# A change to a kernel

A Trainium2 kernel in raw Bass. Each change is traced through the code before it is run; then its result is given, and at the end why.

## The inputs

From the reference program:

~~~python
kernel_name = 'mk_prb_d1_jaxref_r8_f0496d'
_drawn_inputs = setup_inputs
def setup_inputs(seed: int=0):
    np.random.seed(seed)
    _w = jnp.asarray
    def _L0_attn_setup():
        import jax, jax.numpy as jnp
        import numpy as np
        import math
        NUM_HEADS = 16
        def get_slopes(n):
            def pow2(n):
                start = 2 ** (-2 ** (-(math.log2(n) - 3)))
                return [start * start ** i for i in range(n)]
            if math.log2(n).is_integer():
                return pow2(n)
            c = 2 ** math.floor(math.log2(n))
            return pow2(c) + get_slopes(2 * c)[0::2][:n - c]
        key = jax.random.key(seed)
        ks = jax.random.split(key, 5)
        B, T, C = (2, 256, 128)
        return {'x': jax.random.normal(ks[0], (B, T, C), dtype=jnp.float32), 'W_qkv': jax.random.normal(ks[1], (C, 3 * C), dtype=jnp.float32) * 0.02, 'b_qkv': jax.random.normal(ks[2], (3 * C,), dtype=jnp.float32) * 0.02, 'W_proj': jax.random.normal(ks[3], (C, C), dtype=jnp.float32) * 0.02, 'b_proj': jax.random.normal(ks[4], (C,), dtype=jnp.float32) * 0.02}
    _L0_attn_in = _L0_attn_setup()
    def _L0_ffn_setup():
        import jax, jax.numpy as jnp
        import numpy as np
        B, S, D_MODEL, D_FF, E, R, TOP_K = (4, 256, 128, 512, 8, 16, 2)
        key = jax.random.key(seed)
        ks = jax.random.split(key, 9)
        sd = 1.0 / np.sqrt(D_MODEL)
        return {'hidden_states': jax.random.normal(ks[0], (B, S, D_MODEL), jnp.float32), 'wi': jax.random.normal(ks[1], (D_FF, D_MODEL), jnp.float32) * sd, 'bi': jax.random.normal(ks[2], (D_FF,), jnp.float32) * 0.01, 'wo': jax.random.normal(ks[3], (D_MODEL, D_FF), jnp.float32) * (1.0 / np.sqrt(D_FF)), 'bo': jax.random.normal(ks[4], (D_MODEL,), jnp.float32) * 0.01, 'lora_A': jax.random.normal(ks[5], (E, R, D_MODEL), jnp.float32) * sd, 'lora_B': jax.random.normal(ks[6], (E, D_FF, R), jnp.float32) * 0.02, 'gate_w': jax.random.normal(ks[7], (E, D_MODEL), jnp.float32) * sd, 'gate_b': jax.random.normal(ks[8], (E,), jnp.float32) * 0.01}
    _L0_ffn_in = _L0_ffn_setup()
    _d = {'L0_attn_x': _L0_attn_in['x'], 'L0_attn_W_qkv': _L0_attn_in['W_qkv'], 'L0_attn_b_qkv': _L0_attn_in['b_qkv'], 'L0_attn_W_proj': _L0_attn_in['W_proj'], 'L0_attn_b_proj': _L0_attn_in['b_proj'], 'L0_ffn_wi': _L0_ffn_in['wi'], 'L0_ffn_bi': _L0_ffn_in['bi'], 'L0_ffn_wo': _L0_ffn_in['wo'], 'L0_ffn_bo': _L0_ffn_in['bo'], 'L0_ffn_lora_A': _L0_ffn_in['lora_A'], 'L0_ffn_lora_B': _L0_ffn_in['lora_B'], 'L0_ffn_gate_w': _L0_ffn_in['gate_w'], 'L0_ffn_gate_b': _L0_ffn_in['gate_b']}
    _x0 = _d['L0_attn_x']
    _d['L0_attn_x'] = jax.random.normal(jax.random.fold_in(jax.random.key(seed), 1), (4, 1024, 128), dtype=_x0.dtype)
    del _x0
    return _d
def setup_inputs(seed=0):
    import zlib
    import numpy as np
    out = dict(_drawn_inputs(seed))
    spreads = {}
    factors = {'L0_attn_W_qkv': 8.0,
     'L0_attn_b_qkv': 8.0,
     'L0_attn_W_proj': 8.0,
     'L0_attn_b_proj': 3.608,
     'L0_ffn_bi': 8.0,
     'L0_ffn_bo': 6.361,
     'L0_ffn_gate_b': 26.795}
    for name, (base, spread) in spreads.items():
        noise = np.random.default_rng([zlib.crc32(name.encode()), seed]).standard_normal(out[name].shape)
        drawn = base * np.exp(spread * noise) if base else spread * noise
        out[name] = jnp.asarray(drawn.astype(out[name].dtype))
    for name, factor in factors.items():
        out[name] = (out[name] * factor).astype(out[name].dtype)
    return out
~~~

## The kernel

This version passes the check below. Parts that the changes do not touch are left out, as marked.

~~~python
from contextlib import ExitStack
import numpy as np
import concourse.bass as bass
from concourse import mybir
F32 = mybir.dt.float32
BF16 = mybir.dt.bfloat16
ALU = mybir.AluOpType
ACT = mybir.ActivationFunctionType
AX_X = mybir.AxisListType.X
P = 128
B, T, C, H, D = 4, 1024, 128, 16, 8
E, R, F = 8, 16, 512
NT = T // P
TILES = B * NT
CT = 4
CHUNK = CT * P
CHUNKS = TILES // CT
PAIRS = H // 2
UNITS = B * PAIRS
COMBOS_Q = (0, 0, 1, 1, 0, 2)
COMBOS_K = (0, 1, 0, 1, 2, 0)
NC = len(COMBOS_Q)
QK = NC * D
MX = 3
BR = 12
MAIN = 2 * (QK + MX)
ALL = MAIN + 2 * BR
STEP = 32
RING = 3
PROBS = 8
LAG = 2
VP = 32
EPS = 1e-5
SCALE = 1.0 / float(np.sqrt(D))
BV, BP, BO, GB = 0, C, 2 * C, 3 * C
BQ, BK, BI = 0, 1, 2
XV, XA, XG = 0, C, 2 * C
XW = 2 * C + E
def wait(eng, sem, value):
    if isinstance(value, int) and value <= 0:
        return
    eng.wait_ge(sem, value)
def chunks(body, eng, ends=1):
    for c in range(ends):
        body(c, c % 2)
    with eng.Fori(0, CHUNKS // 2 - ends) as t:
        for k in range(ends, ends + 2):
            body(t * 2 + k, k % 2)
    for c in range(CHUNKS - ends, CHUNKS):
        body(c, c % 2)
def build(nc, x, w_q, w_k, w_x, w_i, w_b, w_o, w_p, bias_rows, bias_cols, ident_in, iota_in,
          q_rows, k_rows, const_rows, factors, out):
    with ExitStack() as ctx:
        def sb(name, shape, dt=F32):
            return ctx.enter_context(nc.sbuf_tensor(name, shape, dt))
        def sem(name):
            return ctx.enter_context(nc.semaphore(name))
        q_parts = nc.dram_tensor("q_parts", (UNITS, 2, NC, D, T), BF16, kind="Internal").ap()
        k_parts = nc.dram_tensor("k_parts", (UNITS, 2, NC, D, T), BF16, kind="Internal").ap()
# ... lines 60 to 66 left out
        wp = sb("wp", [P, C])
        k_stage = sb("k_stage", [P, RING, 2, 2, T], BF16)
        psum = ctx.enter_context(nc.psum_tensor("psum", [P, 8, 512], F32))
        with ExitStack() as ph:
            def tmp(name, shape, dt=F32):
                return ph.enter_context(nc.sbuf_tensor(name, shape, dt))
# ... lines 73 to 102 left out
            W_LOADS = 11
            with nc.Block() as block:
                x_v = x.rearrange("b (n p) d -> b p n d", p=P)
                @block.sync
                def _(sp):
                    for b in range(B):
                        sp.dma_start(acc[:, b * NT:(b + 1) * NT, :], x_v[b]).then_inc(s_x[b], 16)
                    for dst, src in ((wq, w_q), (wk, w_k), (wx, w_x), (wi, w_i), (wb, w_b), (wp, w_p),
                                     (brow, bias_rows), (bcol, bias_cols), (ident, ident_in)):
                        sp.dma_start(dst[:, :], src).then_inc(s_w, 16)
                    sp.dma_start(wo[:, :, :], w_o).then_inc(s_w, 16)
                    sp.dma_start(iota[:, :, :], iota_in).then_inc(s_w, 16)
                @block.gpsimd
                def _(pool):
                    nc.gpsimd.memset(k_stage[:, :, :, :, :], 0.0).then_inc(k_blank, 1)
                @block.vector
                def _(dve):
# ... lines 120 to 146 left out
                def _(act):
                    for n in range(TILES):
                        act.wait_ge(s_xc, n // NT + 1)
                        nc.scalar.activation(junk[:, n, :], xc[:, n, :], ACT.Square,
                                             accum_out=ssq[:, n:n + 1]).then_inc(s_ssq, 1)
                    act.wait_ge(s_chain, 1)
                    nc.scalar.activation(root[:, :], var[:, :], ACT.Sqrt).then_inc(s_root, 1)
            phase1(nc, ph, sem, psum, acc, values, brow, bcol, ident, xc, wq, wk, wx, wi, wb, wo, iota,
                   bqs, bo2, rstd, q_parts, k_parts)
        phase2(nc, sem, psum, values, heads_out, ident, ident_b, k_stage, k_blank, q_parts, k_parts,
               q_rows, k_rows, const_rows, factors)
        phase3(nc, sem, psum, acc, heads_out, ident, wp, out)
def phase1(nc, ph, sem, psum, acc, values, brow, bcol, ident, xc, wq, wk, wx, wi, wb, wo, iota,
           bqs, bo2, rstd, q_parts, k_parts):
    def tmp(name, shape, dt=F32):
        return ph.enter_context(nc.sbuf_tensor(name, shape, dt))
# ... lines 163 to 210 left out
    NF = F // P
    SWAPPED, SHIFTED = 12, 14
    PICK = 18
    with nc.Block() as block:
        @block.gpsimd
        def _(pool):
            def norm(c, par):
                wait(pool, xt_ready, c - 1)
                nc.gpsimd.tensor_tensor(
                    xn[:, par], xc[:, bass.ds(c * CT, CT), :],
                    rstd[:, bass.ds(c * CT, CT)].unsqueeze(2).to_broadcast([P, CT, C]), ALU.mult).then_inc(xn_ready, 1)
                nc.gpsimd.tensor_tensor(
                    acc[:, bass.ds(c * CT, CT), :], acc[:, bass.ds(c * CT, CT), :],
                    brow[:, BP:BP + C].unsqueeze(1).to_broadcast([P, CT, C]), ALU.add).then_inc(res_ready, 1)
# ... lines 225 to 241 left out
            def body(c, par):
                if not (isinstance(c, int) and c == CHUNKS - 1):
                    norm(c + 1, 1 - par)
                back(c, par)
            chunks(body, pool)
        @block.tensor
        def _(pe):
            def front(c, par):
                pe.wait_ge(xn_ready, c + 1)
                wait(pe, xt_copied, c)
                for n in range(CT):
                    last = nc.tensor.transpose(psum[:, 0, n * P:(n + 1) * P], xn[:, par, n], ident[:, :])
                last.then_inc(xt_ready, 1)
                pe.wait_ge(xt_copied, c + 1)
                for j, w in enumerate((wq, wk)):
                    wait(pe, qk_copied, 2 * c + j - 1)
                    nc.tensor.matmul(psum[:, 1 + j, :], w[:, :], xnT[:, par], start=True, stop=True).then_inc(qk_ready, 1)
                for n in range(CT):
                    wait(pe, vx_copied, c * CT + n - 1)
                    nc.tensor.matmul(psum[:, 3 + n % 2, 0:XW], xnT[:, par, n * P:(n + 1) * P], wx[:, :],
                                     start=True, stop=True).then_inc(vx_ready, 1)
            def back(c, par):
                for j in range(2):
# ... lines 265 to 269 left out
                    for n in range(CT):
                        last = nc.tensor.transpose(psum[:, 5, n * P:(n + 1) * P], masked[:, j, n], ident[:, :])
                    last.then_inc(mt_ready, 1)
                pe.wait_ge(mt_copied, 2 * c + 2)
                def first_expert(f):
                    wait(pe, in2_used, c * NF + f - 1)
                    fs = slice(f * P, (f + 1) * P)
                    nc.tensor.matmul(psum[:, 6 + f % 2, :], wi[:, fs], xnT[:, par], start=True, stop=False)
                    nc.tensor.matmul(psum[:, 6 + f % 2, :], wb[:, fs], maskedT[:, 0], start=False,
                                     stop=True).then_inc(in_ready, 1)
                def second_expert(f):
                    pe.wait_ge(in1_used, c * NF + f + 1)
                    fs = slice(f * P, (f + 1) * P)
                    nc.tensor.matmul(psum[:, 6 + f % 2, :], wb[:, fs], maskedT[:, 1], start=False, stop=True,
                                     skip_group_check=True).then_inc(in_ready, 1)
                for f in range(0, NF, 2):
                    first_expert(f)
# ... lines 287 to 290 left out
                for n in range(CT):
                    for f in range(NF):
                        last = nc.tensor.matmul(psum[:, 5, n * P:(n + 1) * P], hid[:, f, n * P:(n + 1) * P],
                                                wo[:, f], start=(f == 0), stop=(f == NF - 1))
                last.then_inc(y_ready, 1)
            front(0, 0)
            def body(c, par):
                if not (isinstance(c, int) and c == CHUNKS - 1):
                    front(c + 1, 1 - par)
                back(c, par)
            chunks(body, pe)
        @block.scalar
        def _(act):
            def front(c, par):
                act.wait_ge(xt_ready, c + 1)
                wait(act, y_ready, c - 1)
                nc.scalar.activation(xnT[:, par], psum[:, 0, :], ACT.Copy).then_inc(xt_copied, 1)
                for j, (bias, scale) in enumerate(((bqs[:, :], SCALE), (bcol[:, BK:BK + 1], 1.0))):
                    act.wait_ge(qk_ready, 2 * c + j + 1)
                    wait(act, split, 2 * c * 5 - 5 * (1 - j))
                    nc.scalar.activation(proj[:, j], psum[:, 1 + j, :], ACT.Identity, bias=bias,
                                         scale=scale).then_inc(qk_copied, 1)
            def gate(c):
                act.wait_ge(pick, c * PICK + SHIFTED)
                nc.scalar.activation(expd[:, :, :], shifted[:, :, :], ACT.Exp).then_inc(exps, 1)
                nc.scalar.activation(egap[:, :], gap[:, :], ACT.Exp).then_inc(exps, 1)
            def back(c, par):
                for j in range(2):
                    act.wait_ge(mt_ready, 2 * c + j + 1)
                    nc.scalar.activation(maskedT[:, j], psum[:, 5, :], ACT.Copy).then_inc(mt_copied, 1)
                if not (isinstance(c, int) and c == CHUNKS - 1):
                    gate(c + 1)
                for f in range(0, NF, 2):
# ... lines 324 to 334 left out
            def body(c, par):
                if not (isinstance(c, int) and c == CHUNKS - 1):
                    front(c + 1, 1 - par)
                back(c, par)
            chunks(body, act)
        @block.vector
        def _(dve):
# ... lines 342 to 367 left out
            def choose(c, par):
                step = [0]
                def link(ins):
                    ins.then_inc(pick, 1)
                    step[0] += 1
                    dve.wait_ge(pick, c * PICK + step[0])
                def wide(a):
                    return a.unsqueeze(2).to_broadcast([P, CT, E])
# ... lines 376 to 403 left out
            def back(c, par):
                wait(dve, y_chain, 2 * c)
                dve.wait_ge(y_ready, c + 1)
                nc.vector.tensor_tensor(outb[:, :, :], psum[:, 5, :].rearrange("p (n d) -> p n d", n=CT),
                                        bo2[:, :].unsqueeze(1).to_broadcast([P, CT, C]), ALU.add).then_inc(y_chain, 1)
                dve.wait_ge(y_chain, 2 * c + 1)
                dve.wait_ge(res_ready, c + 1)
                for n in range(CT):
                    tile = acc[:, bass.ds(c * CT + n, 1), :].rearrange("p o d -> p (o d)")
                    last = nc.vector.scalar_tensor_tensor(tile, outb[:, n], vsum[:, par, n:n + 1], tile,
                                                          ALU.mult, ALU.add)
                last.then_inc(y_chain, 1)
            front(0, 0)
            choose(0, 0)
            def body(c, par):
                if not (isinstance(c, int) and c == CHUNKS - 1):
                    front(c + 1, 1 - par)
                    choose(c + 1, 1 - par)
                back(c, par)
            chunks(body, dve)
            dve.wait_ge(y_chain, 2 * CHUNKS)
        @block.sync
        def _(sp):
            def store(c, par):
                for j, (dst, combos) in enumerate(((q_parts, COMBOS_Q), (k_parts, COMBOS_K))):
                    view = dst.rearrange("(b u) a c d t -> b c (u a) d t", b=B)
                    sp.wait_ge(split, 10 * c + 5 * j + 5)
                    for m, part in enumerate(combos):
                        sp.dma_start(
                            view[bass.ds(c // 2, 1), m, :, :, bass.ds((c % 2) * CHUNK, CHUNK)].rearrange(
                                "o g d t -> (o g) d t"),
                            parts[:, j, part]).then_inc(parts_out[j], 16)
            with sp.Fori(0, CHUNKS) as c:
                store(c, 0)
            for j in range(2):
                sp.wait_ge(parts_out[j], 16 * NC * CHUNKS)
def phase2(nc, sem, psum, values, heads_out, ident, ident_b, k_stage, k_blank, q_parts, k_parts,
           q_rows, k_rows, const_rows, factors):
    with ExitStack() as ph:
        def tmp(name, shape, dt=F32):
            return ph.enter_context(nc.sbuf_tensor(name, shape, dt))
        q_stage = tmp("q_stage", [P, RING, T], BF16)
        v_stage = tmp("v_stage", [P, RING, NT, 2, VP])
        probs = tmp("probs", [P, PROBS, 2, CHUNK])
        factor = tmp("factor", [P, RING, 2, P])
        negmax = tmp("negmax", [P, RING, 2, NT, 2])
        m_min = tmp("m_min", [P, 2, NT])
        m_rest = tmp("m_rest", [P, 2, 2, NT])
        m_pad = tmp("m_pad", [P, P], BF16)
        m_parts = m_pad[:, 0:6 * NT].rearrange("p (a k n) -> p a k n", a=2, k=3)
        nought = tmp("nought", [P, 2, NT])
        m_rows = tmp("m_rows", [2 * 3 * NT, P], BF16)
        y_cols = tmp("y_cols", [P, CHUNK])
        y_inv = tmp("y_inv", [P, CT, 4])
        fixed = sem("fixed_rows_staged")
        staged = [sem(f"unit_staged{r}") for r in range(RING)]
        v_zero = sem("v_stage_blank")
        v_staged = sem("v_staged")
        half_ready = sem("max_scores_in_psum")
        half_used = sem("half_maxima")
        m_ready = sem("maxima_ready")
        m_chain = sem("maxima_parts_chain")
        mt_ready = sem("maxima_t_in_psum")
        mt_copied = sem("maxima_t_copied")
        m_staged = [sem(f"maxima_staged{r}") for r in range(RING)]
        s_ready = sem("scores_in_psum")
        e_ready = sem("exponentials")
        d_ready = sem("diagonal_done")
        pv_done = sem("weighted_values")
        y_copied = sem("y_copied")
        yt_ready = sem("y_t_in_psum")
        y_inverse = sem("y_inverse")
        y_done = sem("y_normalised")
        LOADS = 7
        TILE_STEPS = 2 * NT
        HALVES = 2 * NT * 2
        M_STEPS = 5
        Y_BANK, T_BANK = 6, 7
        y_ps = psum[:, Y_BANK]
        misc = psum[:, T_BANK]
        def number(t, v):
            return t * RING + v
        def slot_of(v):
            return v % RING
        def fill(t, v):
            return t + (v // RING + 1)
        def beyond(t, v):
            return isinstance(t, int) and v >= UNITS
        def units(body, eng):
            body(0, 0)
            body(0, 1)
            with eng.Fori(0, (UNITS - 5) // RING) as t:
                for v in range(2, RING + 2):
                    body(t, v)
            for v in range(UNITS - 3, UNITS):
                body(0, v)
        with nc.Block() as block:
            @block.sync
            def _(sp):
                bits = const_rows.bitcast(BF16)
                q_bias, k_bias = q_rows.bitcast(BF16), k_rows.bitcast(BF16)
                def products(a):
                    return slice(a * QK, (a + 1) * QK)
                def most(a):
                    return slice(2 * QK + a * MX, 2 * QK + (a + 1) * MX)
                def bias(a):
                    return slice(MAIN + a * BR, MAIN + (a + 1) * BR)
                sp.wait_ge(k_blank, 1)
                for slot in range(RING):
                    for a in range(2):
                        sp.dma_start(q_stage[bias(a), slot], q_bias).then_inc(fixed, 16)
                        for form in range(2):
                            sp.dma_start(k_stage[most(a), slot, a, form], bits[0, 0:MX]).then_inc(fixed, 16)
                def stage(t, v):
                    u, slot = number(t, v), slot_of(v)
                    wait(sp, pv_done, (u - RING + 1) * NT)
                    sp.dma_start(factor[:, slot],
                                 factors[bass.ds(u % PAIRS, 1)].rearrange("o p a t -> (o p) a t")).then_inc(staged[slot], 16)
                    sp.dma_start(q_stage[0:2 * QK, slot],
                                 q_parts[bass.ds(u, 1)].rearrange("o a c d t -> (o a c d) t")).then_inc(staged[slot], 16)
                    sp.dma_start(q_stage[2 * QK:MAIN, slot], bits[1]).then_inc(staged[slot], 16)
                    for a in range(2):
                        sp.dma_start(
                            k_stage[products(a), slot, a],
                            k_parts[bass.ds(u, 1), a].rearrange("o c d t -> (o c d) t").unsqueeze(1).to_broadcast(
                                [QK, 2, T])).then_inc(staged[slot], 16)
                        sp.dma_start(
                            k_stage[bias(a), slot, a],
                            k_bias[bass.ds(u % PAIRS, 1), a].rearrange("o r f t -> (o r) f t")).then_inc(staged[slot], 16)
                def stage_maxima(t, v):
                    u, slot = number(t, v), slot_of(v)
                    wait(sp, mt_copied, u + 1)
                    sp.dma_start(q_stage[2 * QK:MAIN, slot, :], m_rows[:, :]).then_inc(m_staged[slot], 16)
                stage(0, 0)
                stage(0, 1)
                stage_maxima(0, 0)
                def body(t, v):
                    if not beyond(t, v + 2):
                        stage(t, v + 2)
                    if not beyond(t, v + 1):
                        stage_maxima(t, v + 1)
                units(body, sp)
            @block.gpsimd
            def _(pool):
                nc.gpsimd.memset(v_stage[:, :, :, :, :], 0.0).then_inc(v_zero, 1)
                pool.wait_ge(v_zero, 1)
                nc.gpsimd.memset(v_stage[:, :, :, :, D:D + 1], 1.0).then_inc(v_zero, 1)
                nc.gpsimd.memset(m_pad[:, :], 0.0).then_inc(v_zero, 1)
                nc.gpsimd.memset(nought[:, :, :], 0.0).then_inc(v_zero, 1)
                pool.wait_ge(v_zero, 4)
                def stage_values(t, v):
                    u, slot = number(t, v), slot_of(v)
                    wait(pool, pv_done, (u - RING + 1) * NT)
                    nc.gpsimd.tensor_copy(
                        v_stage[:, slot, :, :, 0:D].rearrange("p n a d -> p (n a) d"),
                        values[:, bass.ds(u, 1)].rearrange("p o n a d -> p (o n a) d")).then_inc(v_staged, 1)
                def maxima(t, v):
                    u, slot = number(t, v), slot_of(v)
                    k = [0]
                    def link(ins):
                        ins.then_inc(m_chain, 1)
                        k[0] += 1
                        wait(pool, m_chain, u * M_STEPS + k[0])
                    wait(pool, m_ready, u + 1)
                    wait(pool, mt_ready, u)
                    link(nc.gpsimd.tensor_tensor(m_parts[:, :, 0], m_min[:, :, :], nought[:, :, :], ALU.add))
                    link(nc.gpsimd.tensor_tensor(m_rest[:, 0], m_min[:, :, :], m_parts[:, :, 0], ALU.subtract))
                    link(nc.gpsimd.tensor_tensor(m_parts[:, :, 1], m_rest[:, 0], nought[:, :, :], ALU.add))
                    link(nc.gpsimd.tensor_tensor(m_rest[:, 1], m_rest[:, 0], m_parts[:, :, 1], ALU.subtract))
                    link(nc.gpsimd.tensor_tensor(m_parts[:, :, 2], m_rest[:, 1], nought[:, :, :], ALU.add))
                stage_values(0, 0)
                stage_values(0, 1)
                maxima(0, 0)
                def body(t, v):
                    u, slot = number(t, v), slot_of(v)
                    for i in range(NT):
                        c = i // CT
                        wait(pool, e_ready, u * TILE_STEPS + 2 * i + c + 1)
                        tile = probs[:, (2 * i + c) % PROBS, :, (i % CT) * P:(i % CT + 1) * P]
                        nc.gpsimd.tensor_tensor(
                            tile, tile,
                            factor[:, slot],
                            ALU.mult).then_inc(d_ready, 1)
                        if i == 1 and not beyond(t, v + 2):
                            stage_values(t, v + 2)
                        if i == NT // 2 and not beyond(t, v + 1):
                            maxima(t, v + 1)
                units(body, pool)
            @block.tensor
            def _(pe):
                def max_half(t, v, a, j, h):
                    u, slot = number(t, v), slot_of(v)
                    if j == 0 and a == 0 and h == 0:
                        pe.wait_ge(staged[slot], fill(t, v) * (LOADS * 16))
                    m = u * HALVES + (a * NT + j) * 2 + h
                    wait(pe, half_used, m - 1)
                    for s0, s1, form, rows in regions_by_keys(j, h):
                        ins = nc.tensor.matmul(
                            psum[:, 4 + h, s0 - h * 512:s1 - h * 512],
                            q_stage[0:rows, slot, j * P:(j + 1) * P],
                            k_stage[0:rows, slot, a, form, s0:s1], start=True, stop=True)
                    ins.then_inc(half_ready, 1)
                def scores(t, v, i, c):
                    u, slot = number(t, v), slot_of(v)
                    n = 2 * i + c
                    if n == 0:
                        pe.wait_ge(m_staged[slot], fill(t, v) * 16)
                    wait(pe, e_ready, u * TILE_STEPS + n - 1)
                    for t0, t1, form, rows in regions_by_queries(i, c):
                        for a in range(2):
                            ins = nc.tensor.matmul(
                                psum[:, 2 * c + a, t0 - c * 512:t1 - c * 512],
                                k_stage[0:rows, slot, a, form, i * P:(i + 1) * P],
                                q_stage[0:rows, slot, t0:t1], start=True, stop=True)
                    ins.then_inc(s_ready, 1)
                def weigh(t, v, i):
                    u, slot = number(t, v), slot_of(v)
                    if i == 0:
                        pe.wait_ge(v_staged, u + 1)
                        wait(pe, y_copied, u)
                    pe.wait_ge(e_ready, u * TILE_STEPS + 2 * i + 2)
                    pe.wait_ge(d_ready, u * NT + i + 1)
                    for a in range(2):
                        for c in range(2):
                            g = 32 * (2 * a + c)
                            ins = nc.tensor.matmul(y_ps[g:g + VP, :], v_stage[:, slot, i, a, :],
                                                   probs[:, (2 * i + c) % PROBS, a, :],
                                                   start=(i == 0), stop=(i == NT - 1))
                    ins.then_inc(pv_done, 1)
                def turn_y(t, v):
                    u = number(t, v)
                    pe.wait_ge(y_copied, u + 1)
                    wait(pe, y_done, 2 * u)
                    pe.wait_ge(mt_copied, UNITS if beyond(t, v + 1) else u + 2)
                    for q in range(CT):
                        ins = nc.tensor.transpose(misc[:, q * P:(q + 1) * P], y_cols[:, q * P:(q + 1) * P], ident[:, :])
                    ins.then_inc(yt_ready, 1)
                def turn_maxima(t, v):
                    u = number(t, v)
                    wait(pe, y_done, 2 * (u - 1))
                    pe.wait_ge(m_chain, (u + 1) * M_STEPS)
                    nc.tensor.transpose(misc.bitcast(BF16)[:, 0:P], m_pad[:, :],
                                        ident_b[:, :]).then_inc(mt_ready, 1)
                pe.wait_ge(fixed, 16 * RING * 6)
                for v, a in ((0, 0), (0, 1), (1, 0)):
                    for j in range(NT):
                        for h in range(2):
                            max_half(0, v, a, j, h)
                turn_maxima(0, 0)
                def body(t, v):
                    start = isinstance(t, int) and v == 0
                    for i in range(NT):
                        def max_part(k):
                            j, h = 2 * (i % CT) + k // 2, k % 2
                            if i < CT and not beyond(t, v + 1):
                                max_half(t, v + 1, 1, j, h)
                            if i >= CT and not beyond(t, v + 2):
                                max_half(t, v + 2, 0, j, h)
                        max_part(0)
                        scores(t, v, i, 0)
                        max_part(1)
                        scores(t, v, i, 1)
                        max_part(2)
                        if i >= LAG:
                            weigh(t, v, i - LAG)
                        elif not start:
                            weigh(t, v - 1, NT + i - LAG)
                        max_part(3)
                        if i == 4 and not start:
                            turn_y(t, v - 1)
                        if i == 6 and not beyond(t, v + 1):
                            turn_maxima(t, v + 1)
                units(body, pe)
                for i in range(NT - LAG, NT):
                    weigh(0, UNITS - 1, i)
                turn_y(0, UNITS - 1)
            @block.scalar
            def _(act):
                def copy_y(t, v):
                    u = number(t, v)
                    act.wait_ge(pv_done, (u + 1) * NT)
                    wait(act, yt_ready, u)
                    nc.scalar.activation(y_cols[:, :], y_ps, ACT.Copy).then_inc(y_copied, 1)
                def copy_maxima(t, v):
                    u = number(t, v)
                    act.wait_ge(mt_ready, u + 1)
                    if not (isinstance(t, int) and v == 0):
                        act.wait_ge(m_staged[slot_of(v - 1)], fill(t, v - 1) * 16)
                    nc.scalar.activation(m_rows[:, :], misc.bitcast(BF16)[0:48, 0:P], ACT.Copy).then_inc(mt_copied, 1)
                copy_maxima(0, 0)
                def body(t, v):
                    u = number(t, v)
                    for i in range(NT):
                        for c in range(2):
                            n = 2 * i + c
                            act.wait_ge(s_ready, u * TILE_STEPS + n + 1)
                            wait(act, pv_done, u * NT + i + 1 - PROBS // 2)
                            nc.scalar.activation(
                                probs[:, n % PROBS], psum[:, 2 * c:2 * c + 2, :], ACT.Exp).then_inc(e_ready, 1)
                        if i == 2 and not (isinstance(t, int) and v == 0):
                            copy_y(t, v - 1)
                        if i == 6 and not beyond(t, v + 1):
                            copy_maxima(t, v + 1)
                units(body, act)
                copy_y(0, UNITS - 1)
            @block.vector
            def _(dve):
                def reduce(t, v, a, j):
                    u, slot = number(t, v), slot_of(v)
                    for h in range(2):
                        dve.wait_ge(half_ready, u * HALVES + (a * NT + j) * 2 + h + 1)
                        nc.vector.tensor_reduce(negmax[:, slot, a, j, h:h + 1], psum[:, 4 + h, :], AX_X, ALU.max,
                                                negate=True).then_inc(half_used, 1)
                    if a == 1 and j == NT - 1:
                        dve.wait_ge(half_used, (u + 1) * HALVES)
                        wait(dve, m_chain, u * M_STEPS)
                        nc.vector.tensor_tensor(m_min[:, :, :], negmax[:, slot, :, :, 0], negmax[:, slot, :, :, 1],
                                                ALU.min).then_inc(m_ready, 1)
                def norm_y(t, v):
                    u = number(t, v)
                    wait(dve, y_done, 2 * u)
                    dve.wait_ge(yt_ready, u + 1)
                    grid = misc.rearrange("p (q g w) -> p q g w", q=CT, g=4)
                    nc.vector.reciprocal(y_inv[:, :, :], grid[:, :, :, D]).then_inc(y_inverse, 1)
                    dve.wait_ge(y_inverse, u + 1)
                    for a in range(2):
                        for c in range(2):
                            dst = heads_out[:, bass.ds(u, 1), c * CT:(c + 1) * CT, a * D:(a + 1) * D]
                            ins = nc.vector.tensor_tensor(
                                dst.rearrange("p o n d -> p (o n) d"), grid[:, :, 2 * a + c, 0:D],
                                y_inv[:, :, 2 * a + c].unsqueeze(2).to_broadcast([P, CT, D]), ALU.mult)
                        ins.then_inc(y_done, 1)
                for j in range(NT):
                    reduce(0, 0, 0, j)
                for j in range(NT):
                    reduce(0, 0, 1, j)
                for j in range(NT):
                    reduce(0, 1, 0, j)
                def body(t, v):
                    for i in range(NT):
                        for j in range(2 * (i % CT), 2 * (i % CT) + 2):
                            if i < CT and not beyond(t, v + 1):
                                reduce(t, v + 1, 1, j)
                            if i >= CT and not beyond(t, v + 2):
                                reduce(t, v + 2, 0, j)
                        if i == 4 and not (isinstance(t, int) and v == 0):
                            norm_y(t, v - 1)
                units(body, dve)
                norm_y(0, UNITS - 1)
                dve.wait_ge(y_done, 2 * UNITS)
def regions_by_keys(j, h):
    lo, hi = h * 512, h * 512 + 512
    spans = ((0, j * P, 1, ALL), (j * P, (j + 1) * P, 0, ALL), ((j + 1) * P, T, 0, MAIN))
    return [(max(lo, s0), min(hi, s1), form, rows) for s0, s1, form, rows in spans if max(lo, s0) < min(hi, s1)]
def regions_by_queries(i, c):
    lo, hi = c * 512, c * 512 + 512
    spans = ((0, i * P, 0, MAIN), (i * P, (i + 1) * P, 0, ALL), ((i + 1) * P, T, 1, ALL))
    return [(max(lo, t0), min(hi, t1), form, rows) for t0, t1, form, rows in spans if max(lo, t0) < min(hi, t1)]
def phase3(nc, sem, psum, acc, heads_out, ident, wp, out):
    with ExitStack() as ph:
        gathered = ph.enter_context(nc.sbuf_tensor("gathered", [P, 2, CT, C], F32))
        turned = ph.enter_context(nc.sbuf_tensor("turned", [P, 2, CHUNK], F32))
        g_ready = sem("gathered_ready")
        t_ready = sem("turned_in_psum")
        t_copied = sem("turned_copied")
        p_ready = sem("projected")
        p_added = sem("projection_added")
        stored = sem("stored")
        out_v = out.rearrange("b (n p) d -> p (b n) d", p=P)
        with nc.Block() as block:
            @block.gpsimd
            def _(pool):
                def body(c, par):
                    wait(pool, t_ready, c - 1)
                    nc.gpsimd.tensor_copy(
                        gathered[:, par].rearrange("p n (u w) -> p n u w", u=PAIRS),
                        heads_out[:, bass.ds((c // 2) * PAIRS, PAIRS), par * CT:(par + 1) * CT].rearrange(
                            "p u n w -> p n u w")).then_inc(g_ready, 1)
                chunks(body, pool, 2)
            @block.tensor
            def _(pe):
                def turn(c, par):
                    pe.wait_ge(g_ready, c + 1)
                    wait(pe, t_copied, c - 1)
                    for n in range(CT):
                        ins = nc.tensor.transpose(psum[:, par, n * P:(n + 1) * P], gathered[:, par, n], ident[:, :])
                    ins.then_inc(t_ready, 1)
                turn(0, 0)
                def body(c, par):
                    if not (isinstance(c, int) and c == CHUNKS - 1):
                        turn(c + 1, 1 - par)
                    pe.wait_ge(t_copied, c + 1)
                    wait(pe, p_added, c - 1)
                    for n in range(CT):
                        ins = nc.tensor.matmul(psum[:, 2 + par, n * P:(n + 1) * P], turned[:, par, n * P:(n + 1) * P],
                                               wp[:, :], start=True, stop=True)
                    ins.then_inc(p_ready, 1)
                chunks(body, pe, 2)
            @block.scalar
            def _(act):
                def body(c, par):
                    act.wait_ge(t_ready, c + 1)
                    wait(act, p_ready, c - 1)
                    nc.scalar.activation(turned[:, par], psum[:, par], ACT.Copy).then_inc(t_copied, 1)
                chunks(body, act, 2)
            @block.vector
            def _(dve):
                def body(c, par):
                    dve.wait_ge(p_ready, c + 1)
                    tiles = acc[:, bass.ds(c * CT, CT), :].rearrange("p n d -> p (n d)")
                    nc.vector.tensor_tensor(tiles, psum[:, 2 + par], tiles, ALU.add).then_inc(p_added, 1)
                chunks(body, dve, 2)
            @block.sync
            def _(sp):
                def body(c, par):
                    sp.wait_ge(p_added, c + 1)
                    sp.dma_start(out_v[:, bass.ds(c * CT, CT), :], acc[:, bass.ds(c * CT, CT), :]).then_inc(stored, 16)
                chunks(body, sp, 2)
                sp.wait_ge(stored, 16 * CHUNKS)
def rounded(v):
    bits = np.asarray(v, np.float32).view(np.uint32)
    return ((bits + 0x7FFF + ((bits >> 16) & 1)) & 0xFFFF0000).astype(np.uint32).view(np.float32)
def constants():
    def parts3(v):
        v = np.asarray(v, np.float32)
        a = rounded(v)
        b = rounded(v - a)
        return a, b, rounded(v - a - b)
    def bits(v):
        return (rounded(v).view(np.uint32) >> 16).astype(np.uint16)
    start = 2.0 ** (-2.0 ** (-(np.log2(H) - 3)))
    slopes = np.array([start * start ** i for i in range(H)]).astype(np.float32)
    pos = np.arange(T)
    lane = pos % P
    steps = range(1, P // STEP)
    q_rows = np.zeros((BR, T), np.float32)
    for m in steps:
        q_rows[m - 1] = lane >= m * STEP
    q_rows[3:6] = 1.0
    q_rows[6:9] = lane
    q_rows[9:12] = (pos // P - NT // 2) * P
    k_rows = np.zeros((H, BR, 2, T), np.float32)
    factors = np.zeros((P, H, P), np.float32)
    s_l, t_l = np.arange(P)[:, None], np.arange(P)[None, :]
    for h in range(H):
        step = rounded(slopes[h:h + 1] * np.float32(STEP))[0]
        for m in steps:
            k_rows[h, m - 1, 0] = np.where(lane < m * STEP, -step, 0.0)
        k_rows[h, 3:6, 1] = parts3(slopes[h] * (pos - T // 2).astype(np.float32))
        for p, part in enumerate(parts3(slopes[h:h + 1])):
            k_rows[h, 6 + p, 1] = -part[0]
            k_rows[h, 9 + p, 1] = -part[0]
        stairs = sum(((s_l < m * STEP) & (t_l >= m * STEP)).astype(np.float64) for m in steps)
        factors[:, h] = np.exp(float(slopes[h]) * np.minimum(s_l - t_l, 0) + float(step) * stairs)
    const_rows = np.stack([np.ones((2 * MX, T), np.float32), np.zeros((2 * MX, T), np.float32)])
    return dict(ident_in=np.eye(P, dtype=np.float32),
                iota_in=np.ascontiguousarray(np.broadcast_to(np.arange(E, dtype=np.float32), (P, CT, E))),
                q_rows=bits(q_rows), k_rows=bits(k_rows).reshape(PAIRS, 2, BR, 2, T),
                const_rows=bits(const_rows),
                factors=factors.reshape(P, PAIRS, 2, P).transpose(1, 0, 2, 3))
def kernel(L0_attn_x, L0_attn_W_qkv, L0_attn_b_qkv, L0_attn_W_proj, L0_attn_b_proj, L0_ffn_wi, L0_ffn_bi,
           L0_ffn_wo, L0_ffn_bo, L0_ffn_lora_A, L0_ffn_lora_B, L0_ffn_gate_w, L0_ffn_gate_b):
    import concourse.bacc as _bacc
    from concourse.bass_utils import run_bass_kernel_spmd as _run
    w_qkv, b_qkv = np.asarray(L0_attn_W_qkv), np.asarray(L0_attn_b_qkv)
    row = np.concatenate([b_qkv[2 * C:], np.asarray(L0_attn_b_proj), np.asarray(L0_ffn_bo),
                          np.asarray(L0_ffn_gate_b)])
    laid = dict(
        x=np.asarray(L0_attn_x),
        w_q=w_qkv[:, 0:C], w_k=w_qkv[:, C:2 * C],
        w_x=np.concatenate([w_qkv[:, 2 * C:], np.asarray(L0_ffn_lora_A).reshape(E * R, C).T,
                            np.asarray(L0_ffn_gate_w).T], axis=1),
        w_i=np.asarray(L0_ffn_wi).T,
        w_b=np.asarray(L0_ffn_lora_B).transpose(0, 2, 1).reshape(E * R, F),
        w_o=np.asarray(L0_ffn_wo).T.reshape(F // P, P, C).transpose(1, 0, 2),
        w_p=np.asarray(L0_attn_W_proj),
        bias_rows=np.broadcast_to(row, (P, row.shape[0])),
        bias_cols=np.concatenate([b_qkv[0:2 * C].reshape(2, C).T, np.asarray(L0_ffn_bi).reshape(F // P, P).T], axis=1),
    )
    laid.update(constants())
    nc = _bacc.Bacc("TRN2", target_bir_lowering=False, num_devices=1)
    arrays, args = {}, {}
    for name, a in laid.items():
        a = np.ascontiguousarray(a)
        arrays[f"in_{name}"] = a
        args[name] = nc.dram_tensor(f"in_{name}", a.shape, mybir.dt.from_np(a.dtype), kind="ExternalInput").ap()
    args["out"] = nc.dram_tensor("out", (B, T, C), F32, kind="ExternalOutput").ap()
    build(nc, **args)
    r = _run(nc, [arrays], core_ids=[0])
    return r.results[0]["out"]
~~~

## The check

Each version is built for the chip and then run in the instruction-level simulator with its race detector on. The run must end, and the outputs must be finite and agree with the reference within bounds. A version can fail by a data race, a semaphore race, a deadlock, NaN or inf, wrong values, a read of memory that it has not written, or a refusal by the build. The simulator fills memory that was never written with NaN and refuses most reads of bytes that still belong to an earlier tile.

## Change 1, to the kernel above

~~~diff
--- before.py
+++ after.py
@@ -603,19 +603,20 @@
                             q_stage[0:rows, slot, j * P:(j + 1) * P],
                             k_stage[0:rows, slot, a, form, s0:s1], start=True, stop=True)
                     ins.then_inc(half_ready, 1)
-                def scores(t, v, i, c):
+                def scores(t, v, i, c, a):
                     u, slot = number(t, v), slot_of(v)
                     n = 2 * i + c
-                    if n == 0:
+                    if n == 0 and a == 0:
                         pe.wait_ge(m_staged[slot], fill(t, v) * 16)
-                    wait(pe, e_ready, u * TILE_STEPS + n - 1)
+                    if a == 0:
+                        wait(pe, e_ready, u * TILE_STEPS + n - 1)
                     for t0, t1, form, rows in regions_by_queries(i, c):
-                        for a in range(2):
-                            ins = nc.tensor.matmul(
-                                psum[:, 2 * c + a, t0 - c * 512:t1 - c * 512],
-                                k_stage[0:rows, slot, a, form, i * P:(i + 1) * P],
-                                q_stage[0:rows, slot, t0:t1], start=True, stop=True)
-                    ins.then_inc(s_ready, 1)
+                        ins = nc.tensor.matmul(
+                            psum[:, 2 * c + a, t0 - c * 512:t1 - c * 512],
+                            k_stage[0:rows, slot, a, form, i * P:(i + 1) * P],
+                            q_stage[0:rows, slot, t0:t1], start=True, stop=True)
+                    if a == 1:
+                        ins.then_inc(s_ready, 1)
                 def weigh(t, v, i):
                     u, slot = number(t, v), slot_of(v)
                     if i == 0:
@@ -659,15 +660,17 @@
                                 max_half(t, v + 1, 1, j, h)
                             if i >= CT and not beyond(t, v + 2):
                                 max_half(t, v + 2, 0, j, h)
-                        max_part(0)
-                        scores(t, v, i, 0)
-                        max_part(1)
-                        scores(t, v, i, 1)
-                        max_part(2)
                         if i >= LAG:
                             weigh(t, v, i - LAG)
                         elif not start:
                             weigh(t, v - 1, NT + i - LAG)
+                        max_part(0)
+                        scores(t, v, i, 0, 0)
+                        max_part(1)
+                        scores(t, v, i, 0, 1)
+                        scores(t, v, i, 1, 0)
+                        max_part(2)
+                        scores(t, v, i, 1, 1)
                         max_part(3)
                         if i == 4 and not start:
                             turn_y(t, v - 1)
~~~

### Trace

1. The diff, hunk by hunk.
   - Hunk 1: `scores` gains an argument `a`. The loop `for a in range(2)` is gone. The `m_staged` and `e_ready` waits run only for `a == 0`, and the `s_ready` increment only for `a == 1`. It touches PSUM banks `2 * c + a` (0 to 3), `k_stage` and `q_stage`.
   - Hunk 2: in the PE `body`, the `weigh` block moves from after `max_part(2)` to the top of the iteration. The score calls become (c=0,a=0), `max_part(1)`, (0,1), (1,0), `max_part(2)`, (1,1), `max_part(3)`. It touches banks 4 and 5 (maxima), bank 6 (`Y_BANK`), `probs`, and the semaphores `e_ready`, `d_ready`, `v_staged`, `y_copied`, `pv_done`, `half_used`.
   - The omitted parts (back, build, choose, front) belong to phase 1 and the setup. The phase 2 queues are printed whole.

2. `scores`, completion signal. Does `s_ready` still cover both heads' banks? ACT reads `psum[:, 2 * c:2 * c + 2, :]` after `s_ready` reaches `u * TILE_STEPS + n + 1`. The increment sits on the last matmul of the `a == 1` call. The Trainium skill's page on TensorE says that matmuls start and complete in program order, so the a=0 matmuls into bank 2c, issued earlier, are complete as well. One increment is issued per (i, c), 16 per unit, which matches `TILE_STEPS`. The signal holds.

3. `scores`, bank reuse. For n=2 (i=1, c=0) in unit 0, the a=0 call waits for `e_ready` ≥ 1, which means that the exponential of n=0 has left banks 0 and 1. The a=1 call writes bank 1 later on the same in-order queue, so it is behind that wait too. For n=3 the wait is 2, and banks 2 and 3 are free. The `m_staged` wait precedes every score matmul of the unit for the same reason. `ins` is defined in each call, because `regions_by_queries` never returns an empty list: for i=0, c=1 it gives (512, 1024, form 1, `ALL`), and for i=7, c=0 it gives (0, 512, form 0, `MAIN`). These pieces are unchanged and stay within one bank.

4. Could the interleaved `max_part(1)` stall PE between the a=0 and a=1 halves? `max_half` waits for `half_used` ≥ m-1, which DVE raises in `reduce` after waiting on `half_ready`, an increment of an earlier `max_half`. DVE's only other waits are `m_chain` at the last key block and `yt_ready` in `norm_y` at i == 4. The order of `max_half` calls relative to `turn_y` and `turn_maxima` is as before. Neither path needs the `s_ready` of the half-issued score tile, so this interleaving closes.

5. `weigh` moved, ordinary trips. In iteration i it handles tile i-2, and waits for `e_ready` ≥ u*16 + 2(i-2) + 2 and `d_ready` ≥ u*8 + i - 1. For i=5 of unit 0, that is `e_ready` ≥ 8 and `d_ready` ≥ 4. Scores n=0 to 7 were issued in iterations 0 to 3, so ACT can reach 8, and GpSimd can multiply tile 3 after it. ACT's own guard `pv_done` ≥ u*8 + i + 1 - 4 for i=4 needs `pv_done` ≥ 1, from `weigh` of tile 0 in iteration 2. That closes.

6. `weigh` moved, unit boundary. In iteration 0 of unit 1 it calls `weigh(t, v - 1, 6)`, waiting for `e_ready` ≥ 14 and `d_ready` ≥ 7; iteration 1 calls tile 7, waiting for 16 and 8. All 16 score tiles of unit 0 were issued in unit 0's iterations. These waits are reachable, and `pv_done` reaches 8 in iteration 1.

7. `weigh` moved, first tile of a unit. It has two extra waits:
   `if i == 0: pe.wait_ge(v_staged, u + 1)` and `wait(pe, y_copied, u)`.
   Tile 0 falls in PE iteration 2. `v_staged` comes from GpSimd's `stage_values(0, 0)` and `stage_values(0, 1)` at the start, so 2 is available for unit 1. The question is who can supply `y_copied` ≥ u at that point. For unit 0 the value is 0, and `wait` returns at once.

8. Unit 1, iteration 2. The only increment of `y_copied` is in ACT's `copy_y`. ACT's `body` for unit 1 runs, for i=2, both passes of `for c in range(2)` first, each with
   `act.wait_ge(s_ready, u * TILE_STEPS + n + 1)`,
   and only then `if i == 2 and not (...): copy_y(t, v - 1)`. With u=1 and n=4, 5, the waits are `s_ready` ≥ 21 and ≥ 22.
   PE has by then issued 16 score tiles for unit 0 and n=0 to 3 of unit 1, so `s_ready` can reach 20. At the top of iteration 2 PE executes `weigh(0, 1, 0)` and waits for `y_copied` ≥ 1. Scores n=4 and n=5 of unit 1 come after that wait in PE's stream.
   ACT waits for 21 before it can reach `copy_y`. PE waits for `copy_y` before it can issue the matmuls that raise `s_ready` to 21.

9. Can anything break the cycle? `copy_y` is called in two places, `body` at i == 2 and the final `copy_y(0, UNITS - 1)`, both on ACT's in-order stream. `s_ready` is incremented only in `scores`. The Trainium skill's TensorE page lets PE pull only weight loads ahead of matmuls, with matmuls kept in program order, so n=4 cannot pass the wait. Before the move, `scores(2, 0)` and `scores(2, 1)` stood before `weigh`, and so ACT could reach `copy_y`. The cycle is closed on every schedule.

10. Remaining places before that point. In unit 0, the four column groups of `y_ps` start in distinct 32-partition quadrants of bank 6, as their code is untouched. The probs ring: ACT's exponential of i=4 overwrites slot 0 only after `pv_done` ≥ 1. No new operand shape or name appears in either hunk, and no new unwritten bytes are read.

11. Weighing. The split of `scores` is sound. The moved `weigh` makes PE wait for `y_copied` ≥ 1 in unit 1, iteration 2, ahead of the score matmuls on which ACT's `copy_y` depends. No earlier race or wrong read was found in unit 0. The forecast is a deadlock between PE and ACT, with the other queues stopping behind them.

Verdict before the run: it deadlocks (chance of passing: 2 in 100).

### Result

The version deadlocked.

~~~text
DeadlockException: Deadlock detected!
simulate(): machine quiescent with 16 timeline(s) still parked — deadlock:
  core 0 I-1690: parked on SemWait { wait: SyncWait { sync_type: semaphore, id: 146, ant_name: Some("maxima_t_copied"), wait_mode: sem_ge_imm, wait_value: Some(3), wait_reg: None }, receive_overhead_ns: 0 }
  core 0 I-1881: parked on SemWait { wait: SyncWait { sync_type: semaphore, id: 151, ant_name: Some("exponentials"), wait_mode: sem_ge_imm, wait_value: Some(21), wait_reg: None }, receive_overhead_ns: 35 }
  core 0 I-2593: parked on SemWait { wait: SyncWait { sync_type: semaphore, id: 154, ant_name: Some("y_copied"), wait_mode: sem_ge_imm, wait_value: Some(1), wait_reg: None }, receive_overhead_ns: 12 }
  core 0 I-4437: parked on SemWait { wait: SyncWait { sync_type: semaphore, id: 150, ant_name: Some("scores_in_psum"), wait_mode: sem_ge_imm, wait_value: Some(21), wait_reg: None }, receive_overhead_ns: 4 }
  core 0 I-5164: parked on SemWait { wait: SyncWait { sync_type: semaphore, id: 141, ant_name: Some("max_scores_in_psum"), wait_mode: sem_ge_imm, wait_value: Some(89), wait_reg: None }, receive_overhead_ns: 7 }
[cut]
~~~

## Trying a fix

Step 8 found this fault: I-2593 is PE awaiting `y_copied` 1, I-4437 ACT awaiting `scores_in_psum` 21, and I-1881 Pool awaiting `exponentials` 21. A repair must issue `copy_y` before the exponentials of i=2; moving it after i=1 keeps both the head split and the early `weigh`.

~~~diff
--- before.py
+++ after.py
@@ -704,5 +704,5 @@
                             nc.scalar.activation(
                                 probs[:, n % PROBS], psum[:, 2 * c:2 * c + 2, :], ACT.Exp).then_inc(e_ready, 1)
-                        if i == 2 and not (isinstance(t, int) and v == 0):
+                        if i == 1 and not (isinstance(t, int) and v == 0):
                             copy_y(t, v - 1)
                         if i == 6 and not beyond(t, v + 1):
~~~

In unit 1, `copy_y` now needs `pv_done` 8, supplied by `weigh` of tile 7 at the top of PE iteration 1, and ACT needs only `s_ready` 20 before it. `y_copied` 1 can then release iteration 2. `yt_ready` comes from `turn_y` one unit earlier, so no new cycle appears. Bank 6 stays guarded by the same waits, and increment counts are unchanged. The remaining risk is a fault later in the steady loop. Chance of passing: 94 in 100.

The patched version passed the check.

The run confirms that the earlier `copy_y` ends the deadlock; it was not run on a chip. The patch cures the fault and keeps both hunks. The exponentials of i=2 now follow the copy. "A repair must issue `copy_y` before the exponentials of i=2" is too strong: on PE, `weigh` of tile 0 alone could instead go back behind the score calls of iteration 2.

## Why change 1 failed

The rule is in the code: each queue meets its waits in order, so a wait may not stand ahead of the instructions that lead to its own increment. In the original kernel, both score tiles of i = 2 preceded `weigh`, which protected the same wait. The Trainium skill's page on debugging hangs names unsatisfiable semaphore waits as a cause, so a chip would hang too (not run).

The trace in hindsight. The forecast was right, and by the true cause. Step 8 decided it, and step 9 closed the other ways out; the result bears out both.

Step 4 contains a false statement: "DVE's only other waits are `m_chain` at the last key block and `yt_ready`" (the block is misnamed too: `j` selects a block of `q_stage`, so it is the last query block). The code also has `dve.wait_ge(half_used, (u + 1) * HALVES)`, `wait(dve, y_done, 2 * u)`, `dve.wait_ge(y_inverse, u + 1)` and the final `y_done` wait. DVE itself raises all of these, so the step's conclusion stands.

The patched version keeps the split of `scores` and passed, which agrees with steps 2 to 4 on that split.

To carry over. When a block with a semaphore wait moves earlier on one queue, find the other queue's increment and list every wait in front of it; any of those fed by instructions that now follow the moved block closes a cycle, as here at the first unit boundary.
